# A change to a kernel

A Trainium2 kernel in raw Bass. Each change is traced through the code before it is run; then its result is given, and at the end why.

## The inputs

From the reference program:

~~~python
kernel_name = 'mk_flamingo_gated_d1_seqx_r2_4f3292'
~~~

The reference program's inputs, by name, type and shape:

~~~text
x: float32 [4, 1024, 1024]
ctx_2048: float32 [4, 1024, 1024]
g_xattn: float32 [1]
g_ffn: float32 [1]
L0_xattn_w: float32 [1024]
L0_xattn_u: float32 [1024]
L0_ffn_W0: float32 [4096, 1024]
L0_ffn_bias0: float32 [4096]
L0_ffn_W1: float32 [1024, 4096]
L0_ffn_bias1: float32 [1024]
~~~

## The kernel

This version passes the check below.

~~~python
from contextlib import ExitStack
import numpy as np
import concourse.bass as bass
from concourse import mybir
ALU = mybir.AluOpType
ACT = mybir.ActivationFunctionType
F32 = mybir.dt.float32
F16 = mybir.dt.float16
P = 128
B, L, H, N = 4, 1024, 1024, 4096
CB = H // P
TILES = L // P
HALF = 512
HT = HALF // P
UNITS = 2 * CB
NB = N // P
Q = 4
STEPS = NB // Q
GROUPS1 = 2 * NB
GROUPS = GROUPS1 + 2 * CB
SLOTS = 4 * NB
BANKS = 3
RING1, RING2 = 5, 3
EPS = 1e-5
W_SCALE = 1024.0
U_MAX = 88.0
SEED = 1e-30
UNIT_SLOT = {}
LN1_SLOT = {}
LN2_SLOT = {}
def place_front():
    for i, k in enumerate((5, 6, 9, 12, 14, 17, 20, 22)):
        UNIT_SLOT[CB + i] = k
    for i, k in enumerate((37, 38, 41, 44, 46, 49, 52, 54, 64, 65, 68, 71, 73, 76, 79, 81)):
        UNIT_SLOT[UNITS + i] = k
    for i in range(HT):
        LN1_SLOT[HT + i] = 1 + i
        LN1_SLOT[2 * HT + i] = 33 + i
        LN1_SLOT[3 * HT + i] = 60 + i
        LN2_SLOT[HT + i] = (27 + i, 29 + i)
    for i in range(TILES):
        LN2_SLOT[TILES + i] = (88 + 2 * i, 90 + 2 * i)
    for i in range(HT):
        LN1_SLOT[2 * TILES + i] = 107 + i
    for b in (1, 2):
        at, n, T = SLOTS * b, UNITS * (b + 1), TILES * (b + 1)
        for i, k in enumerate((1, 4, 8, 12, 16, 20, 24, 28, 37, 40, 44, 48, 52, 56, 60, 64)):
            UNIT_SLOT[n + i] = at + k
        for i in range(HT):
            LN1_SLOT[T + HT + i] = at + 33 + i
            if b + 2 < B:
                LN1_SLOT[T + TILES + i] = at + 119 + i
        for i in range(TILES):
            LN2_SLOT[T + i] = (at + 72 + 6 * i, at + 75 + 6 * i)
place_front()
UNITS_AT = {k: [n for n in UNIT_SLOT if UNIT_SLOT[n] == k] for k in set(UNIT_SLOT.values())}
LN1_AT = {k: T for T, k in LN1_SLOT.items()}
X2T_AT = {k[0]: T for T, k in LN2_SLOT.items()}
X2_AT = {k[1]: T for T, k in LN2_SLOT.items()}
def group_of(b, k):
    if k < GROUPS1:
        return GROUPS * b + k
    return GROUPS * b + GROUPS1 + (k - GROUPS1) // Q if k % Q == Q - 1 else None
def ring_slot(g):
    if g < NB:
        return g % RING1, g // RING1
    slot = (g - NB) % RING2
    return slot, (g - NB) // RING2 + len(range(slot, NB, RING1))
def build(nc, x, xT, vT, g_xattn, g_ffn, w, u, wrow, w0, bias0, w1, bias1, out):
    x2_dram = nc.dram_tensor("x2_dram", (B, CB, P, 2, HALF), F32).ap()
    x2_view = x2_dram.rearrange("b (h c) p u t -> b c u p h t", h=2)
    parts_dram = nc.dram_tensor("parts_dram", (2 * STEPS, P, 2 * Q * 1024), F16).ap()
    with ExitStack() as ctx:
        def sb(name, shape, dt=F32):
            return ctx.enter_context(nc.sbuf_tensor(name, shape, dt))
        def ps(name, shape, dt=F32):
            return ctx.enter_context(nc.psum_tensor(name, shape, dt))
        def sem(name):
            return ctx.enter_context(nc.semaphore(name))
        def sems(name, n=2):
            return [sem(f"{name}{i}") for i in range(n)]
        ident, ident16 = sb("ident", [P, P]), sb("ident16", [P, P], F16)
        gates, tg = sb("gates", [P, 2]), sb("tg", [P, 2])
        power, negt = sb("power", [P, 1]), sb("negt", [P, TILES])
        w_u, wn, decay = sb("w_u", [P, 2, CB]), sb("wn", [P, CB]), sb("decay", [P, CB])
        wp, uu, bonus, shift = sb("wp", [P, CB]), sb("uu", [P, CB]), sb("bonus", [P, CB]), sb("shift", [P, CB])
        grow = sb("grow", [P, H])
        b0, b1 = sb("b0", [P, NB]), sb("b1", [P, CB])
        xin = sb("xin", [P, HT, H])
        stats, mv, rstd = sb("stats", [P, 2, 2, 6]), sb("mv", [P, 2, 2, 2]), sb("rstd", [P, 2, 2, 2])
        xh = sb("xh", [P, H], F16)
        V = sb("V", [P, 2, HALF])
        S = sb("S", [P, 2, 2, HALF + 1])
        state = sb("state", [P, UNITS, 2])
        X2 = sb("X2", [P, UNITS, HALF])
        XT = sb("XT", [P, CB, L], F16)
        DT = sb("DT", [P, NB, L], F16)
        stage = sb("stage", [P, RING2, 1024])
        W = sb("W", [P, 2, 2, Q, 1024], F16)
        e16 = sb("e16", [P, 2, HALF], F16)
        xo = sb("xo", [P, 2, L])
        ring = [stage[:, i, :] for i in range(RING2)] + [xo[:, i, :] for i in range(2)]
        acc = [ps(f"acc{i}", [P, HALF]) for i in range(BANKS)]
        front = [ps(f"front{i}", [P, 2, HALF]) for i in range(2)]
        back = ps("back", [P, CB, P], F16)
        s_const, s_pool0, s_dve0, s_act0 = (sem(f"s_{n}") for n in ("const", "pool0", "dve0", "act0"))
        x_landed, v_landed, xT_landed = sems("x_landed", HT), sems("v_landed"), sems("xT_landed", 4)
        x2_stored, xo_landed, out_stored = sems("x2_stored"), sems("xo_landed"), sems("out_stored")
        wst_landed, w_landed, w_stored = sems("wst_landed", RING1), sems("w_landed"), sems("w_stored")
        bn_done, mv_done, ve_done, rstd_done = (sems(n) for n in ("bn_done", "mv_done", "ve_done", "rstd_done"))
        xn_done, xn_ready, xh_ready = sem("xn_done"), sem("xn_ready"), sem("xh_ready")
        kt_done, e_ready, y_done, x2_done = (sem(n) for n in ("kt_done", "e_ready", "y_done", "x2_done"))
        seeded, ev_done, q_done, p_done, den_done, num_done, rec_done, begun, saved = (
            sem(n) for n in ("seeded", "ev_done", "q_done", "p_done", "den_done", "num_done", "rec_done", "begun",
                             "saved"))
        x2t_done, xt_done, xt_copied = sem("x2t_done"), sem("xt_done"), sem("xt_copied")
        hi_done, ws_done, lo_done = sem("hi_done"), sem("ws_done"), sem("lo_done")
        mm_done, acc_drained, out_added = sem("mm_done"), sem("acc_drained"), sem("out_added")
        block = ctx.enter_context(nc.Block())
        def unit_banks(n):
            if n < CB and n % 3 == 2:
                return acc[0][:, :], acc[1][:, :]
            pair = front[n % 3 if n < CB else n % 2]
            return pair[:, 0, :], pair[:, 1, :]
        def last_stage_of(b):
            return GROUPS * (b + 1)
        @block.sync
        def _(sp):
            def load_x(T):
                half, slot = T // HT, T % HT
                if half:
                    sp.wait_ge(kt_done, CB * half)
                sp.dma_start(xin[:, slot, :], x[T]).then_inc(x_landed[slot], 16)
            def load_v(n):
                if n >= 2:
                    sp.wait_ge(ev_done, n - 1)
                sp.dma_start(V[:, n % 2, :], vT[n // UNITS, n % UNITS]).then_inc(v_landed[n % 2], 16)
            def load_xT(n):
                b, i = divmod(n, UNITS)
                if n >= 4:
                    sp.wait_ge(x2_done, n - 3)
                if b:
                    sp.wait_ge(x2t_done, TILES * (b - 1) + HT * (i // CB + 1))
                    sp.wait_ge(x2_stored[(b - 1) % 2], 16 * CB * ((b - 1) // 2 + 1))
                sp.dma_start(X2[:, i, :], xT[b, i]).then_inc(xT_landed[n % 4], 16)
            def store_x2(n):
                b, i = divmod(n, UNITS)
                sp.wait_ge(x2_done, n + 1)
                sp.dma_start(x2_dram[b, i // 2], X2[:, i - 1:i + 1, :]).then_inc(x2_stored[b % 2], 16)
            def load_piece(g):
                slot, n = ring_slot(g)
                if n:
                    sp.wait_ge(lo_done, NB if g < NB + RING2 and g >= NB else g - (RING1 if g < NB else RING2) + 1)
                src = w0[g] if g < NB else w1[g - NB]
                sp.dma_start(ring[slot], src).then_inc(wst_landed[slot], 16)
            def store_piece(g):
                s = g // Q
                sp.wait_ge(lo_done, g + 1)
                sp.dma_start(parts_dram[s].rearrange("p (a q n) -> p a q n", a=2, q=Q)[:, :, g % Q, :],
                             W[:, s % 2, :, g % Q, :]).then_inc(w_stored[s % 2], 16)
            def load_parts(s, groups):
                sp.wait_ge(mm_done, groups)
                sp.dma_start(W[:, s % 2, :, :, :].rearrange("p a q n -> p (a q n)"), parts_dram[s])\
                    .then_inc(w_landed[s % 2], 16)
            def load_xo(b, s):
                if b or s >= 2:
                    sp.wait_ge(out_stored[s % 2], 16 * (HT * b + s // 2))
                sp.wait_ge(x2_stored[b % 2], 16 * CB * (b // 2 + 1))
                if b == 0 and s < 2:
                    sp.wait_ge(lo_done, NB)
                sp.dma_start(xo[:, s % 2, :].rearrange("p (h t) -> p h t", h=2), x2_view[b, s // 2, s % 2])\
                    .then_inc(xo_landed[s % 2], 16)
            def store_out(b, s):
                sp.wait_ge(out_added, 2 * CB * b + 2 * (s + 1))
                sp.dma_start(out[b, s], xo[:, s % 2, :]).then_inc(out_stored[s % 2], 16)
            for T in range(HT):
                load_x(T)
            load_v(0)
            load_v(1)
            for n in range(4):
                load_xT(n)
            for g in range(RING1):
                load_piece(g)
            for n in range(CB):
                load_v(n + 2)
                if n < 4:
                    for g in (2 * n, 2 * n + 1):
                        store_piece(g)
                        load_piece(g + RING1)
                load_xT(n + 4)
                if n % 2:
                    store_x2(n)
                if n == 5:
                    for T in range(HT, 2 * HT):
                        load_x(T)
            for b in range(B):
                for k in range(SLOTS):
                    K = SLOTS * b + k
                    if b == 0:
                        if 1 <= k <= NB - 2 * Q:
                            store_piece(k - 1 + 2 * Q)
                            if k - 1 + 2 * Q + RING1 < NB:
                                load_piece(k - 1 + 2 * Q + RING1)
                        if k == NB - Q:
                            sp.wait_ge(w_stored[0], 16 * NB // 2)
                            load_parts(0, NB - Q)
                            sp.wait_ge(w_stored[1], 16 * NB // 2)
                        if NB <= k < 2 * NB - Q and k % Q == 0:
                            load_parts((k - NB) // Q + 1, k)
                        if k == NB + 2 * Q:
                            for g in range(NB, NB + RING2):
                                load_piece(g)
                        g = None
                        if GROUPS1 - Q < k <= GROUPS1:
                            g = NB + k - GROUPS1 + Q - 1
                        elif GROUPS1 < k <= SLOTS - 2 * Q and (k - GROUPS1 - 1) % (2 * Q) < Q:
                            g = NB + Q * ((k - GROUPS1 - 1) // (2 * Q) + 1) + (k - GROUPS1 - 1) % (2 * Q)
                        if g is not None:
                            if g + RING2 < 2 * NB:
                                load_piece(g + RING2)
                            store_piece(g)
                        if k == SLOTS - 2 * Q:
                            sp.wait_ge(w_stored[0], 16 * NB)
                            sp.wait_ge(w_stored[1], 16 * NB)
                            load_parts(0, group_of(0, k - 1) + 1)
                    elif k % (2 * Q) == 0 and not (b == B - 1 and k == SLOTS - 2 * Q):
                        load_parts((k // (2 * Q) + 1) % (2 * STEPS),
                                   GROUPS * b if k == 0 else group_of(b, k - 1) + 1)
                    for n in UNITS_AT.get(K, ()):
                        if n + 2 < UNITS * B:
                            load_v(n + 2)
                        if n % UNITS < UNITS - 4:
                            load_xT(n + 4)
                        if n % 2 == 0 and n % UNITS and n > CB:
                            store_x2(n - 1)
                        if n % CB == CB - 1 and (n + 1) // CB < 2 * B:
                            for T in range((n + 1) // CB * HT, ((n + 1) // CB + 1) * HT):
                                load_x(T)
                    for n in UNITS_AT.get(K - 4, ()):
                        if n % UNITS == UNITS - 1:
                            store_x2(n)
                    for n in UNITS_AT.get(K + 3, ()):
                        if n % UNITS == 0:
                            for i in range(4):
                                load_xT(n + i)
                    if k >= GROUPS1 - 2 and (k + 2) % (2 * Q) == 0 and k + 2 < SLOTS:
                        load_xo(b, (k + 2 - GROUPS1) // (2 * Q))
                    if k >= GROUPS1 + 2 * Q and k % (2 * Q) == 2:
                        store_out(b, (k - GROUPS1) // (2 * Q) - 1)
                    if b and k == 2:
                        store_out(b - 1, STEPS - 1)
            store_out(B - 1, STEPS - 1)
            for slot in range(2):
                sp.wait_ge(out_stored[slot], 16 * HT * B)
        @block.gpsimd
        def _(pool):
            nc.gpsimd.memset(ident[:, :], 0.0).then_inc(s_pool0, 1)
            nc.gpsimd.memset(power[:, :], -0.5).then_inc(s_pool0, 1)
            nc.gpsimd.iota(negt[:, :], [[-P, TILES]], base=0, channel_multiplier=-1,
                           allow_small_or_imprecise_dtypes=True).then_inc(s_pool0, 1)
            nc.gpsimd.memset(state[:, 0:CB, :], SEED).then_inc(s_pool0, 1)
            pool.wait_ge(s_pool0, 4)
            nc.gpsimd.affine_select(out=ident[:, :], in_=ident[:, :], compare_op=ALU.not_equal, fill=1.0,
                                    base=0, pattern=[[-1, P]], channel_multiplier=1).then_inc(s_pool0, 1)
            pool.wait_ge(s_pool0, 5)
            nc.gpsimd.tensor_copy(ident16[:, :], ident[:, :]).then_inc(s_pool0, 1)
            def rstd_of(i, T):
                pool.wait_ge(ve_done[i], T + 1)
                nc.gpsimd.tensor_tensor(rstd[:, i, T % 2, 1:2], rstd[:, i, T % 2, 0:1], power[:, :], ALU.pow)\
                    .then_inc(rstd_done[i], 1)
            def residual(n):
                pool.wait_ge(y_done, n + 1)
                pool.wait_ge(xT_landed[n % 4], 16 * (n // 4 + 1))
                slot = X2[:, n % UNITS, :]
                nc.gpsimd.tensor_tensor(slot, slot, S[:, n % 2, 1, 0:HALF], ALU.add).then_inc(x2_done, 1)
            def lo_piece(g):
                pool.wait_ge(ws_done, g + 1)
                nc.gpsimd.tensor_tensor(W[:, (g // Q) % 2, 1, g % Q, :], ring[ring_slot(g)[0]],
                                        W[:, (g // Q) % 2, 0, g % Q, :], ALU.subtract).then_inc(lo_done, 1)
            for T in range(HT):
                rstd_of(0, T)
            for n in range(CB):
                if n < 4:
                    lo_piece(2 * n)
                residual(n)
                if n < 4:
                    lo_piece(2 * n + 1)
            for T in range(HT):
                rstd_of(1, T)
            for b in range(B):
                for k in range(SLOTS):
                    K = SLOTS * b + k
                    if K + 1 in LN1_AT:
                        rstd_of(0, LN1_AT[K + 1])
                    if K in X2T_AT:
                        rstd_of(1, X2T_AT[K])
                    for n in UNITS_AT.get(K - 3, ()):
                        residual(n)
                    if b == 0 and 1 <= k <= NB - 2 * Q:
                        lo_piece(k - 1 + 2 * Q)
                    if b == 0 and GROUPS1 - Q <= k < GROUPS1:
                        lo_piece(NB + k - GROUPS1 + Q)
                    if b == 0 and GROUPS1 <= k < SLOTS - 2 * Q and k % (2 * Q) < Q:
                        lo_piece(NB + Q * ((k - GROUPS1) // (2 * Q) + 1) + k % Q)
        @block.scalar
        def _(act):
            for to, src in ((grow[:, :], wrow), (w_u[:, 0, :], w), (w_u[:, 1, :], u), (gates[:, 0:1], g_xattn),
                            (gates[:, 1:2], g_ffn), (b0[:, :], bias0), (b1[:, :], bias1)):
                act.dma_start(to, src).then_inc(s_const, 16)
            act.wait_ge(s_const, 16 * 7)
            act.wait_ge(s_dve0, 3)
            nc.scalar.activation(tg[:, :], gates[:, :], ACT.Tanh).then_inc(s_act0, 1)
            nc.scalar.activation(decay[:, :], wn[:, :], ACT.Exp).then_inc(s_act0, 1)
            act.wait_ge(s_dve0, 5)
            nc.scalar.activation(bonus[:, :], uu[:, :], ACT.Exp).then_inc(s_act0, 1)
            def exps(n):
                act.wait_ge(kt_done, n + 1)
                if n == 0:
                    act.wait_ge(s_dve0, 6)
                bank = unit_banks(n)[0]
                nc.scalar.activation(bank, bank, ACT.Exp, bias=shift[:, n % CB:n % CB + 1]).then_inc(e_ready, 1)
            def copy_xt(T):
                act.wait_ge(xt_done, T + 1)
                tile = T % TILES
                nc.scalar.activation(XT[:, :, P * tile:P * (tile + 1)], back[:, :, :], ACT.Copy)\
                    .then_inc(xt_copied, 1)
            def hi_piece(g):
                s = g // Q
                slot, n = ring_slot(g)
                act.wait_ge(wst_landed[slot], 16 * (n + 1))
                if 2 <= s < STEPS:
                    act.wait_ge(mm_done, g - 2 * Q + 1)
                elif s >= STEPS:
                    v = s - STEPS
                    act.wait_ge(mm_done, GROUPS1 - Q * (2 - v) + Q if v < 2 else GROUPS1 + 2 * (v - 1))
                if g % Q == 0 and s >= 2:
                    act.wait_ge(w_stored[s % 2], 16 * Q * (s // 2))
                nc.scalar.activation(W[:, s % 2, 0, g % Q, :], ring[slot], ACT.Copy, scale=W_SCALE)\
                    .then_inc(hi_done, 1)
                act.wait_ge(hi_done, g + 1)
                nc.scalar.activation(ring[slot], ring[slot], ACT.Copy, scale=W_SCALE).then_inc(ws_done, 1)
            def gelu(b, k):
                m = GROUPS * b + k
                half, nb = divmod(k, NB) if b == 0 else (k % 2, k // 2)
                act.wait_ge(mm_done, m + 1)
                nc.scalar.activation(DT[:, nb, HALF * half:HALF * (half + 1)], acc[m % BANKS][:, :], ACT.Gelu,
                                     bias=b0[:, nb:nb + 1], scale=1.0 / W_SCALE).then_inc(acc_drained, 1)
            def round_e(b, g):
                m = GROUPS * b + GROUPS1 + g
                act.wait_ge(mm_done, m + 1)
                if b or g >= 2:
                    act.wait_ge(out_added, 2 * CB * b + g - 1)
                nc.scalar.activation(e16[:, g % 2, :], acc[m % BANKS][:, :], ACT.Identity,
                                     bias=b1[:, g // 2:g // 2 + 1], scale=1.0 / W_SCALE).then_inc(acc_drained, 1)
            for n in range(CB):
                exps(n)
                if n < 4:
                    hi_piece(2 * n)
                    hi_piece(2 * n + 1)
            for T in range(HT):
                copy_xt(T)
            for b in range(B):
                for k in range(SLOTS):
                    K = SLOTS * b + k
                    for n in UNITS_AT.get(K, ()):
                        exps(n)
                    if K in X2_AT:
                        copy_xt(X2_AT[K])
                    if k < GROUPS1:
                        gelu(b, k)
                    elif k % Q == Q - 1:
                        round_e(b, (k - GROUPS1) // Q)
                    if b == 0 and k < NB - 2 * Q:
                        hi_piece(k + 2 * Q)
                    if b == 0 and GROUPS1 - Q - 1 <= k < GROUPS1 - 1:
                        hi_piece(NB + k - GROUPS1 + Q + 1)
                    if b == 0 and GROUPS1 - 1 <= k < SLOTS - 2 * Q - 1 and (k + 1) % (2 * Q) < Q:
                        hi_piece(NB + Q * ((k + 1 - GROUPS1) // (2 * Q) + 1) + (k + 1) % Q)
        @block.vector
        def _(dve):
            def stats_of(i, T, halves, free):
                if T >= 2:
                    dve.wait_ge(free, T - 1)
                if T >= 1:
                    dve.wait_ge(mv_done[i], T)
                for h in range(2):
                    nc.vector.bn_stats(stats[:, i, h, :], halves[h]).then_inc(bn_done[i], 1)
                dve.wait_ge(bn_done[i], 2 * T + 2)
                nc.vector.bn_aggr(mv[:, i, T % 2, :], stats[:, i, :, :].rearrange("p h k -> p (h k)"))\
                    .then_inc(mv_done[i], 1)
                dve.wait_ge(mv_done[i], T + 1)
                nc.vector.tensor_scalar(rstd[:, i, T % 2, 0:1], mv[:, i, T % 2, 1:2], EPS, None, ALU.add)\
                    .then_inc(ve_done[i], 1)
            def stats_x(T):
                dve.wait_ge(x_landed[T % HT], 16 * (T // HT + 1))
                stats_of(0, T, [xin[:, T % HT, 0:HALF], xin[:, T % HT, HALF:H]], xn_done)
            def norm_x(T):
                row = xin[:, T % HT, :]
                dve.wait_ge(rstd_done[0], T + 1)
                nc.vector.tensor_scalar(row, row, mv[:, 0, T % 2, 0:1], rstd[:, 0, T % 2, 1:2],
                                        ALU.subtract, ALU.mult).then_inc(xn_done, 1)
                dve.wait_ge(xn_done, T + 1)
                if T == 0:
                    dve.wait_ge(s_dve0, 2)
                    dve.wait_ge(s_pool0, 6)
                nc.vector.scalar_tensor_tensor(row, grow[:, :], negt[:, T % TILES:T % TILES + 1], row,
                                               ALU.mult, ALU.add).then_inc(xn_ready, 1)
            def post(T):
                dve.wait_ge(x2t_done, T + 1)
                rows = front[T % 2]
                stats_of(1, T, [rows[:, 0, :], rows[:, 1, :]], xh_ready)
                dve.wait_ge(rstd_done[1], T + 1)
                if T:
                    dve.wait_ge(xt_done, T)
                nc.vector.tensor_scalar(xh[:, :], rows[:, :, :].rearrange("p h c -> p (h c)"),
                                        mv[:, 1, T % 2, 0:1], rstd[:, 1, T % 2, 1:2],
                                        ALU.subtract, ALU.mult).then_inc(xh_ready, 1)
            def unit(n):
                b, i, j, c = n // UNITS, n % UNITS, n % 2, n % CB
                E, EV = unit_banks(n)
                S_p, S_q = S[:, j, 0, :], S[:, j, 1, :]
                if n >= 2:
                    dve.wait_ge(x2_done, n - 1)
                dve.wait_ge(v_landed[j], 16 * (n // 2 + 1))
                if i < CB:
                    nc.vector.tensor_scalar(state[:, i, 0:1], V[:, j, 0:1], SEED, None, ALU.mult)\
                        .then_inc(begun, 1)
                    dve.wait_ge(begun, CB * b + i + 1)
                else:
                    dve.wait_ge(saved, CB * b + c + 1)
                nc.vector.tensor_copy(S[:, j, :, 0], state[:, i, :]).then_inc(seeded, 1)
                dve.wait_ge(e_ready, n + 1)
                nc.vector.tensor_tensor(EV, E, V[:, j, :], ALU.mult).then_inc(ev_done, 1)
                dve.wait_ge(seeded, n + 1)
                nc.vector.tensor_tensor_scan(S_q[:, 1:], decay[:, c:c + 1].to_broadcast([P, HALF]), E,
                                             S_q[:, 0:1], ALU.mult, ALU.add).then_inc(q_done, 1)
                dve.wait_ge(ev_done, n + 1)
                nc.vector.tensor_tensor_scan(S_p[:, 1:], decay[:, c:c + 1].to_broadcast([P, HALF]), EV,
                                             S_p[:, 0:1], ALU.mult, ALU.add).then_inc(p_done, 1)
                dve.wait_ge(q_done, n + 1)
                nc.vector.scalar_tensor_tensor(E, E, bonus[:, c:c + 1], S_q[:, 0:HALF], ALU.mult, ALU.add)\
                    .then_inc(den_done, 1)
                dve.wait_ge(p_done, n + 1)
                nc.vector.scalar_tensor_tensor(EV, EV, bonus[:, c:c + 1], S_p[:, 0:HALF], ALU.mult, ALU.add)\
                    .then_inc(num_done, 1)
                if i < CB:
                    nc.vector.tensor_copy(state[:, i + CB, :], S[:, j, :, HALF]).then_inc(saved, 1)
                dve.wait_ge(den_done, n + 1)
                nc.vector.reciprocal(S_q[:, 0:HALF], E).then_inc(rec_done, 1)
                dve.wait_ge(num_done, n + 1)
                dve.wait_ge(rec_done, n + 1)
                nc.vector.scalar_tensor_tensor(S_q[:, 0:HALF], EV, tg[:, 0:1], S_q[:, 0:HALF],
                                               ALU.mult, ALU.mult).then_inc(y_done, 1)
            def add_out(b, g):
                s, half = divmod(g, 2)
                dve.wait_ge(acc_drained, GROUPS * b + GROUPS1 + g + 1)
                dve.wait_ge(xo_landed[s % 2], 16 * (HT * b + s // 2 + 1))
                o = xo[:, s % 2, HALF * half:HALF * (half + 1)]
                nc.vector.scalar_tensor_tensor(o, e16[:, half, :], tg[:, 1:2], o, ALU.mult, ALU.add)\
                    .then_inc(out_added, 1)
            dve.wait_ge(s_const, 16 * 7)
            nc.vector.tensor_scalar(wp[:, :], w_u[:, 0, :], 0.0, None, ALU.max).then_inc(s_dve0, 1)
            nc.vector.tensor_scalar(grow[:, :], grow[:, :], 0.0, None, ALU.max).then_inc(s_dve0, 1)
            nc.vector.tensor_scalar(wn[:, :], w_u[:, 0, :], 0.0, None, ALU.min).then_inc(s_dve0, 1)
            dve.wait_ge(s_dve0, 3)
            nc.vector.tensor_tensor(uu[:, :], w_u[:, 1, :], wp[:, :], ALU.add).then_inc(s_dve0, 1)
            dve.wait_ge(s_dve0, 4)
            nc.vector.tensor_scalar(uu[:, :], uu[:, :], U_MAX, None, ALU.min).then_inc(s_dve0, 1)
            dve.wait_ge(s_dve0, 5)
            nc.vector.tensor_scalar(shift[:, :], uu[:, :], 0.0, -0.5, ALU.max, ALU.mult).then_inc(s_dve0, 1)
            dve.wait_ge(s_pool0, 6)
            stats_x(0)
            for T in range(HT):
                if T + 1 < HT:
                    stats_x(T + 1)
                norm_x(T)
            dve.wait_ge(s_act0, 3)
            for n in range(CB):
                unit(n)
            for T in range(HT):
                post(T)
            for b in range(B):
                for k in range(SLOTS):
                    K = SLOTS * b + k
                    if K + 1 in LN1_AT:
                        stats_x(LN1_AT[K + 1])
                    if K in LN1_AT:
                        norm_x(LN1_AT[K])
                    for n in UNITS_AT.get(K, ()):
                        unit(n)
                    if K in X2T_AT:
                        post(X2T_AT[K])
                    if k > GROUPS1 and k % Q == 1 and k >= GROUPS1 + Q:
                        add_out(b, (k - GROUPS1) // Q - 1)
                    if b and k == 1:
                        add_out(b - 1, 2 * CB - 1)
            add_out(B - 1, 2 * CB - 1)
        @block.tensor
        def _(pe):
            def transpose_piece(n, j):
                c = n % CB
                bank = unit_banks(n)[0]
                return nc.tensor.transpose(bank[:, P * j:P * (j + 1)], xin[:, j, P * c:P * (c + 1)], ident[:, :])
            def unit(n):
                b, i = divmod(n, UNITS)
                if i % CB == 0:
                    pe.wait_ge(xn_ready, TILES * b + HT * (i // CB) + HT)
                    if n:
                        pe.wait_ge(xh_ready, TILES * b if b else HT)
                pe.wait_ge(y_done, n - 1 if n >= CB else n - 2)
                for j in range(HT):
                    mm = transpose_piece(n, j)
                mm.then_inc(kt_done, 1)
            def tokens_x2(T):
                b, tile = divmod(T, TILES)
                h = tile // HT
                pe.wait_ge(x2_done, UNITS * b + CB * (h + 1))
                pe.wait_ge(y_done, UNITS * b + (UNITS if b else CB * (h + 1)))
                if T >= 2:
                    pe.wait_ge(xh_ready, T - 1)
                for c in range(CB):
                    mm = nc.tensor.transpose(front[T % 2][:, c // HT, P * (c % HT):P * (c % HT + 1)],
                                             X2[:, CB * h + c, P * (tile % HT):P * (tile % HT + 1)], ident[:, :])
                mm.then_inc(x2t_done, 1)
            def channels_x2(T):
                pe.wait_ge(xh_ready, T + 1)
                if T:
                    pe.wait_ge(xt_copied, T)
                for c in range(CB):
                    mm = nc.tensor.transpose(back[:, c, :], xh[:, P * c:P * (c + 1)], ident16[:, :])
                mm.then_inc(xt_done, 1)
            def group1(b, k):
                m = GROUPS * b + k
                if b == 0:
                    half, nb = divmod(k, NB)
                    if half == 0:
                        pe.wait_ge(lo_done, nb + 1)
                    elif nb % Q == 0:
                        pe.wait_ge(w_landed[(nb // Q) % 2], 16 * (nb // Q // 2 + 1))
                else:
                    nb, half = divmod(k, 2)
                    if k % (2 * Q) == 0:
                        pe.wait_ge(w_landed[(nb // Q) % 2], 16 * (Q + CB * (b - 1) + nb // Q // 2 + 1))
                if m >= BANKS:
                    pe.wait_ge(acc_drained, m - BANKS + 1)
                for c in range(CB):
                    for part in range(2):
                        mm = nc.tensor.matmul(acc[m % BANKS][:, :], W[:, (nb // Q) % 2, part, nb % Q, P * c:P * (c + 1)],
                                              XT[:, c, HALF * half:HALF * (half + 1)],
                                              start=(c == 0 and part == 0), stop=(c == CB - 1 and part == 1))
                mm.then_inc(mm_done, 1)
            def quarter2(b, k):
                g, q = divmod(k - GROUPS1, Q)
                s, half = divmod(g, 2)
                m = GROUPS * b + GROUPS1 + g
                if b == 0 and half == 0:
                    pe.wait_ge(lo_done, NB + Q * s + q + 1)
                if b and half == 0 and q == 0:
                    pe.wait_ge(w_landed[s % 2], 16 * (Q + CB * (b - 1) + Q + s // 2 + 1))
                if q == 0:
                    pe.wait_ge(acc_drained, m - BANKS + 1)
                if g == 0 and q == Q - 1:
                    pe.wait_ge(acc_drained, GROUPS * b + GROUPS1)
                for c in range(CB):
                    nb = CB * q + c
                    for part in range(2):
                        mm = nc.tensor.matmul(acc[m % BANKS][:, :], W[:, s % 2, part, q, P * c:P * (c + 1)],
                                              DT[:, nb, HALF * half:HALF * (half + 1)],
                                              start=(nb == 0 and part == 0), stop=(nb == NB - 1 and part == 1))
                if q == Q - 1:
                    mm.then_inc(mm_done, 1)
            pe.wait_ge(s_pool0, 6)
            for j in range(HT):
                pe.wait_ge(xn_ready, j + 1)
                for n in range(3):
                    mm = transpose_piece(n, j)
                    if j == HT - 1:
                        mm.then_inc(kt_done, 1)
            for n in range(3, CB):
                unit(n)
            for T in range(HT):
                tokens_x2(T)
                if T:
                    channels_x2(T - 1)
            channels_x2(HT - 1)
            for b in range(B):
                for k in range(SLOTS):
                    K = SLOTS * b + k
                    for n in UNITS_AT.get(K, ()):
                        unit(n)
                    if K in X2_AT:
                        channels_x2(X2_AT[K])
                    if K in X2T_AT:
                        tokens_x2(X2T_AT[K])
                    if k == 0:
                        pe.wait_ge(xt_copied, TILES * (b + 1) if b else HT)
                    if b == 0 and k == NB:
                        pe.wait_ge(xt_copied, TILES)
                    if k < GROUPS1:
                        group1(b, k)
                    else:
                        quarter2(b, k)
def kernel(x, ctx_2048, g_xattn, g_ffn, L0_xattn_w, L0_xattn_u, L0_ffn_W0, L0_ffn_bias0, L0_ffn_W1,
           L0_ffn_bias1):
    import concourse.bacc as bacc
    from concourse.bass_utils import run_bass_kernel_spmd
    def blocks(v, n):
        return np.asarray(v).reshape(n, P).T
    def units(v):
        return np.asarray(v).reshape(B, 2, HALF, CB, P).transpose(0, 1, 3, 4, 2).reshape(B, UNITS, P, HALF)
    arrays = {
        "x": np.asarray(x).reshape(B * TILES, P, H),
        "xT": units(x),
        "vT": units(ctx_2048),
        "g_xattn": np.broadcast_to(np.asarray(g_xattn).reshape(1, 1), (P, 1)),
        "g_ffn": np.broadcast_to(np.asarray(g_ffn).reshape(1, 1), (P, 1)),
        "w": blocks(L0_xattn_w, CB),
        "u": blocks(L0_xattn_u, CB),
        "wrow": np.broadcast_to(np.asarray(L0_xattn_w).reshape(1, H), (P, H)),
        "w0": np.asarray(L0_ffn_W0).reshape(NB, P, CB, P).transpose(0, 3, 2, 1).reshape(NB, P, 1024),
        "bias0": blocks(L0_ffn_bias0, NB),
        "w1": np.asarray(L0_ffn_W1).reshape(CB, P, Q, CB, P).transpose(0, 2, 4, 3, 1).reshape(NB, P, 1024),
        "bias1": blocks(L0_ffn_bias1, CB),
    }
    arrays = {n: np.ascontiguousarray(a) for n, a in arrays.items()}
    nc = bacc.Bacc("TRN2", target_bir_lowering=False, num_devices=1)
    args = {n: nc.dram_tensor(f"{n}_in", a.shape, mybir.dt.from_np(a.dtype), kind="ExternalInput").ap()
            for n, a in arrays.items()}
    out = nc.dram_tensor("out", (B, CB, P, L), F32, kind="ExternalOutput").ap()
    build(nc, **args, out=out)
    r = run_bass_kernel_spmd(nc, [{f"{n}_in": a for n, a in arrays.items()}], core_ids=[0])
    return r.results[0]["out"].reshape(B, H, L).transpose(0, 2, 1)
~~~

## The check

Each version is built for the chip and then run in the instruction-level simulator with its race detector on. The run must end, and the outputs must be finite and agree with the reference within bounds. A version can fail by a data race, a semaphore race, a deadlock, NaN or inf, wrong values, a read of memory that it has not written, or a refusal by the build. The simulator fills memory that was never written with NaN and refuses most reads of bytes that still belong to an earlier tile. The race detector takes semaphore waits and drains, with what follows from them, as order. Queue order serves between TensorE's matmuls and transposes, except in the row-tile case below; on another engine it does not order a compute instruction's write after an earlier compute instruction's read, whatever the distance. It also counts as data races, when nothing orders them, two engines on one PSUM bank and 32-partition quadrant, reads included; two matmuls from different row tiles of one tiling mode into one bank and quadrant; and two Pool instructions in which different Q7 cores both read or both write the same 16 partitions, the cores being counted from each operand's start partition. A wait on an engine's compute instruction covers its earlier compute instructions. Most reads of SBUF or PSUM bytes last written under another tensor's name are refused, padding included.

## Change 1, to the kernel above

~~~diff
--- before.py
+++ after.py
@@ -124,6 +124,9 @@
             return pair[:, 0, :], pair[:, 1, :]
         def last_stage_of(b):
             return GROUPS * (b + 1)
+        def parts_to_w(engine, s):
+            engine.dma_start(W[:, s % 2, :, :, :].rearrange("p a q n -> p (a q n)"), parts_dram[s])\
+                .then_inc(w_landed[s % 2], 16)
         @block.sync
         def _(sp):
             def load_x(T):
@@ -160,8 +163,7 @@
                              W[:, s % 2, :, g % Q, :]).then_inc(w_stored[s % 2], 16)
             def load_parts(s, groups):
                 sp.wait_ge(mm_done, groups)
-                sp.dma_start(W[:, s % 2, :, :, :].rearrange("p a q n -> p (a q n)"), parts_dram[s])\
-                    .then_inc(w_landed[s % 2], 16)
+                parts_to_w(sp, s)
             def load_xo(b, s):
                 if b or s >= 2:
                     sp.wait_ge(out_stored[s % 2], 16 * (HT * b + s // 2))
@@ -205,8 +207,6 @@
                             sp.wait_ge(w_stored[0], 16 * NB // 2)
                             load_parts(0, NB - Q)
                             sp.wait_ge(w_stored[1], 16 * NB // 2)
-                        if NB <= k < 2 * NB - Q and k % Q == 0:
-                            load_parts((k - NB) // Q + 1, k)
                         if k == NB + 2 * Q:
                             for g in range(NB, NB + RING2):
                                 load_piece(g)
@@ -223,9 +223,6 @@
                             sp.wait_ge(w_stored[0], 16 * NB)
                             sp.wait_ge(w_stored[1], 16 * NB)
                             load_parts(0, group_of(0, k - 1) + 1)
-                    elif k % (2 * Q) == 0 and not (b == B - 1 and k == SLOTS - 2 * Q):
-                        load_parts((k // (2 * Q) + 1) % (2 * STEPS),
-                                   GROUPS * b if k == 0 else group_of(b, k - 1) + 1)
                     for n in UNITS_AT.get(K, ()):
                         if n + 2 < UNITS * B:
                             load_v(n + 2)
@@ -324,6 +321,9 @@
                 tile = T % TILES
                 nc.scalar.activation(XT[:, :, P * tile:P * (tile + 1)], back[:, :, :], ACT.Copy)\
                     .then_inc(xt_copied, 1)
+            def load_parts(s, groups):
+                act.wait_ge(mm_done, groups)
+                parts_to_w(act, s)
             def hi_piece(g):
                 s = g // Q
                 slot, n = ring_slot(g)
@@ -362,6 +362,11 @@
             for b in range(B):
                 for k in range(SLOTS):
                     K = SLOTS * b + k
+                    if b == 0 and NB <= k < 2 * NB - Q and k % Q == 0:
+                        load_parts((k - NB) // Q + 1, k)
+                    if b and k % (2 * Q) == 0 and not (b == B - 1 and k == SLOTS - 2 * Q):
+                        load_parts((k // (2 * Q) + 1) % (2 * STEPS),
+                                   GROUPS * b if k == 0 else group_of(b, k - 1) + 1)
                     for n in UNITS_AT.get(K, ()):
                         exps(n)
                     if K in X2_AT:
~~~

### Trace

1. The diff, hunk by hunk.
- Hunk 1 adds `parts_to_w(engine, s)`: DMA `parts_dram[s]` to `W[:, s % 2]`, `w_landed[s % 2]` += 16.
- Hunk 2: SP's `load_parts` calls the helper with the same operands.
- Hunk 3: SP drops the batch-0 loads at k = 32, 36, ..., 56 (s = 1..7), each with its `mm_done` wait.
- Hunk 4: SP drops the loads for b ≥ 1 at k % 8 == 0, each with its `mm_done` wait.
- Hunk 5: ACT gets `load_parts`: a wait on `mm_done`, then the DMA on ACT's queue.
- Hunk 6: ACT issues both dropped families at the head of slot k. SP keeps `load_parts(0, 28)` at k = 28 and the load at k = 120 of batch 0.

2. Legality. Both sides are F16, with no cast and no transpose. The Trainium skill, "DMA: Bandwidth & Descriptors", gives plain copies to SP or ACT as HWDGE, and ACT already issues the constant loads. The shapes are those of the old call.

3. Who wrote `parts_dram[s]` before ACT reads it in batch 0? The writer is SP's `store_piece`, which increments `w_stored[s % 2]`. In the old code every load followed SP's `wait_ge(w_stored[0], 512)` and `wait_ge(w_stored[1], 512)` at k = 28. The expression `16 * NB // 2` evaluates left to right as 512 // 2 = 256. Pieces 0..31 give 16 stores per parity, and 16 × 16 = 256, so the value is 256, not 512, and it means all W0 stores. ACT needs its own path to both waits.
- ACT's own waits in `hi_piece`: g = 24 (s = 6) waits `w_stored[0] >= 16*4*3 = 192`, covering s = 0, 2, 4. g = 28 (s = 7) waits `w_stored[1] >= 192`, covering s = 1, 3, 5. Both run at k = 16 and k = 20, before k = 32.
- s = 6 is loaded at k = 52 with `mm_done >= 52`. Group 32 waits `w_landed[0] >= 16`, the SP load at k = 28, which SP issues after `w_stored[0] >= 256`. Covered.
- s = 7 is loaded at k = 56. Step 4 takes up `w_stored[1]`.

4. The wait `sp.wait_ge(w_stored[1], 16 * NB // 2)` stands after `load_parts(0, NB - Q)`, so that load is issued without it. Do stores 28..31, which read `W[:, 1, :, q, :]` (s = 7), finish before ACT overwrites `W[:, 1]`?
- ACT's first load is at k = 32: s = (32 − 32)//4 + 1 = 1, destination `W[:, 1]`, with the only wait `act.wait_ge(mm_done, 32)`.
- `mm_done >= 32` means groups 0..31 are done. Those wait `lo_done >= nb + 1` and `acc_drained`; group 31 needs `lo_done >= 32`. Pool's `lo_piece` waits on `ws_done` only. These order the producers of `W[:, 1]` and the matmul readers, not the store DMAs.
- SP issues `store_piece(28..31)` at k = 21..24, each after `lo_done >= g + 1`.

5. Is there another path from `w_stored[1] >= 256` to ACT before k = 32?
- ACT's own `w_stored` waits so far reach 192 on each parity. The next ones are `hi_piece(32)` at k = 59 (`w_stored[0] >= 256`) and `hi_piece(36)` at k = 63 (`w_stored[1] >= 16*4*4 = 256`). Both come after k = 32.
- Through SP: a path could run through a DMA that SP issues after that wait at k = 28 and that ACT depends on by k = 32. `UNIT_SLOT` places units 8..15 at 5..22 and unit 16 at 37. SP at k = 28..31 has no unit at K. `K - 4` hits unit 15 at k = 26, and `K + 3` hits unit 16 at k = 34. So SP issues nothing between the wait and k = 34.
- ACT's other waits before k = 32 include `exps` up to 15, `copy_xt(4..7)` at k = 29..32, and `gelu` on `mm_done`. PE's tokens and channels for T = 4..7 depend on `x2_done`, `y_done` and `xh_ready`. Those rest on `load_v` and `load_xT` for units up to 15, all issued by k = 20. `load_x(8..11)` at k = 22 follows store 29 in SP's queue, but its consumers start at slot 32 on DVE. The Trainium skill, "DMA: Bandwidth & Descriptors", states that only the full completion count orders DMAs and that completion is not FIFO per issuing engine.
- PE waits on `w_landed` first at group 32, which `mm_done >= 32` does not include.
So ACT's DMA writes `W[:, 1]` with no wait on the four store DMAs that read `W[:, 1, :, 0..3, :]`. This is a write after an unordered read in SBUF, between DMAs of two queues. The missing order holds on every schedule.

6. Later loads in batch 0. At k = 36 the load is s = 2 into `W[:, 0]` with `mm_done >= 36`. Groups 32..35 read the s = 0 copy and waited for its landing, so this one is ordered. The read of `parts_dram[7]` at k = 56 needs stores 28..31. SP's `load_xT(16..19)` at k = 34 follow the wait, and `load_v(18)` at k = 37 does too. Unit 18's DVE wait on `v_landed` leads through `y_done` to PE's unit 20 at slot 46 (`y_done >= 19`), then to `mm_done >= 56`. That read is ordered.

7. Batches 1..3. At b = 1, k = 0: s = 1, `mm_done >= 80`. The group before, 79, is s = 7 of the second stage, the last reader of `W[:, 1]`. Are all stores complete? SP's load at k = 120 follows both waits at 512. PE's group1(1, 0) waits on it only later, but ACT's `hi_piece` waits cover less. The last stores (g = 60..63) read `W[:, 1]`, are issued at k = 113..116, and are followed by SP's waits at 120. `LN1_SLOT` and the units place no SP load after 120 that group 79 depends on. `load_xo(0, 7)` is at k = 118. ACT's `round_e(0, 15)` waits `out_added >= 14`, which depends on xo loads up to s = 6. A second unordered write into `W[:, 1]` appears here, later than the first.

8. Deadlock? ACT's wait for `mm_done >= k` at slot k repeats what `gelu(k − 1)` already waited. In the second stage `group_of(b, k − 1) + 1` equals the wait of `round_e` at k − 1. No new cycle forms on ACT.

9. SP's lost `mm_done` waits. `load_piece(32..34)` at k = 40 waits `lo_done >= 32`. `load_xo` waits `out_stored`, `x2_stored` and `lo_done`. `load_x` waits `kt_done`, and `load_xT` waits `x2_done`, `x2t_done` and `x2_stored`. Each carries a wait for its own buffer. `w_landed` increments from the two queues stay separated, since each load waits for groups that consumed the previous landing of that parity.

10. Weighing. The first fault met is at batch 0, k = 32: ACT's `parts_to_w(act, 1)` overwrites `W[:, 1]` while stores 28..31 have no ordering edge to it, because `w_stored[1] >= 256` stayed on SP. The same gap recurs at batch 1, k = 0. The build should accept the kernel and no hang is expected. The forecast is a data race on `W`.

Verdict before the run: it fails with a data race (chance of passing: 4 in 100).

### Result

The version failed with a data race.

~~~text
RaceCondition: Single-core race (core 0)
WRITE(W) without proper synchronization with prior op READ(W) that updates w_stored1 to 208, but this WRITE only waited on w_stored1 >= 192. Both are SDMA packets (numbered per (queue, engine) ring, over the whole run, in the order their producers registered them): prior is packets on HWDGE queue of SP (qSPDynamicHW) engines 0,1,2,3,4,5,6,7,8,9,10,11,12,13,14,15 (#108 on engine 0); current is packets on HWDGE queue of Activation (qActDynamicHW) engines 0,1,2,3,4,5,6,7,8,9,10,11,12,13,14,15 (#7 on engine 0): different DMA queues, and nothing but a waited semaphore orders packets across queues.  [cut]
Prior Instruction I-254 :  SP DMACopy wait:S[lo_done]>=29 out=[dt.float16@parts_dram_set+7340032:[[4096, 256], [1, 1], [1, 1024]]] in=[dt.float16@W_set+8192:[[16384, 128], [4096, 2], [1, 1024]]] queue=qSPDynamicHW mode=Copy oob_is_err=True cce_op=AluOpType.bypass single_packet=False ant_dge_precooked=False  update:S[w_stored1]+=16
Current Instruction I-1688 : ACT DMACopy wait:S[mm_done]>=32 out=[dt.float16@W_set+8192:[[16384, 128], [1, 8192]]] in=[dt.float16@parts_dram_set+1048576:[[8192, 128], [1, 8192]]] queue=qActDynamicHW mode=Copy oob_is_err=True cce_op=AluOpType.bypass single_packet=False ant_dge_precooked=True  update:S[w_landed1]+=16
~~~

## Trying a fix

Steps 4 and 5 found it: store 28 (`lo_done` 29) raises `w_stored1` to 208, while ACT's write of `W[:, 1]`, at `mm_done` 32, stands on 192. ACT needs `w_stored[1]` at 256 there, and at 512 for the same gap from step 7.

~~~diff
--- before.py
+++ after.py
@@ -363,4 +363,8 @@
                 for k in range(SLOTS):
                     K = SLOTS * b + k
+                    if b == 0 and k == NB:
+                        act.wait_ge(w_stored[1], 16 * NB // 2)
+                    if b == 1 and k == 0:
+                        act.wait_ge(w_stored[1], 16 * NB)
                     if b == 0 and NB <= k < 2 * NB - Q and k % Q == 0:
                         load_parts((k - NB) // Q + 1, k)
~~~

The waits put stores 28..31 and 60..63 before ACT's overwrites. Parity 0 follows through `w_landed[0]`, whose SP loads wait for the stores. Both counts are reached by stores that need nothing ACT issues later, so no deadlock is expected. The stores beyond 256 follow SP's own wait for 256, which rules out a semaphore race. The remaining risk is an order that SP's dropped `mm_done` waits supplied elsewhere; each remaining load appears to guard its own buffer. Chance of passing: 90 in 100.

The patched version passed the check.

In the simulator the pass confirms that no race is left on `W`, and no deadlock; the patched version was not run on a chip. The patch cures the fault: ACT waits for exactly the stores concerned. Its later work, `gelu(0, 32)` included, now also stands behind them. The two waits could stand in ACT's `load_parts` instead. Neither was tested alone, so the run does not prove the one for 512.

## Why change 1 failed

The deciding rule is the message's: across DMA queues only a waited semaphore orders packets. The Trainium skill, "DMA: Bandwidth & Descriptors", agrees that the full completion count is the ordering a kernel has. In the original kernel SP issued this load behind its own wait for 256.

A chip is exposed too: nothing holds the load until stores 28..31 finish, so a late store can put s = 1 weights into `parts_dram[7]`; how often is not run.

The trace in hindsight. Steps 4 and 5 decided it: ACT has no path to the full count on `w_stored[1]` before the k = 32 load.

Step 3: "every load followed" both waits is false for `load_parts(0, NB - Q)`, which precedes the `w_stored[1]` wait; step 4 corrects it. Its "512" is 256, corrected in the same step.

Step 5 lists "`copy_xt(4..7)`" among waits "before k = 32"; `copy_xt(7)` runs in slot 32 after the load, so 4..6 precede it.

Step 7's second gap holds in the code: `hi_piece(60)` waits for 448, and 512 is needed. The patched version closes it with the wait at b = 1, k = 0; its failure alone is not run. The pass bears out steps 8 and 9 for the simulator. It also bears out step 6's reading that the load of s = 2 is ordered after the landing of the s = 0 copy. It does not test step 6's path to the read of `parts_dram[7]`, since the added wait at b = 0, k = 32 orders that read directly; the path holds in the code.

To carry over. When a DMA moves to another engine's queue, list the waits that stood earlier in the old queue, not just the one inside the moved helper. For each DMA that still reads the destination or writes the source, compare its completion count with the highest count the new engine has waited for, itself or through another engine's waits.
